# A change to a kernel

A Trainium2 kernel in raw Bass. Each change is traced through the code before it is run; then its result is given, and at the end why.

## The inputs

From the reference program:

~~~python
kernel_name = 'mk_seq_postln_d2_jaxref_r8_ebc5c9'
~~~

The reference program's inputs, by name, type and shape:

~~~text
L0_attn_x: float32 [16, 256, 128]
L0_attn_W_in: float32 [256, 128]
L0_attn_b_in: float32 [256]
L0_attn_conv_w: float32 [256, 1, 4]
L0_attn_conv_b: float32 [256]
L0_attn_W_x: float32 [64, 256]
L0_attn_b_x: float32 [64]
L0_attn_W_dt: float32 [64, 256]
L0_attn_b_dt: float32 [64]
L0_attn_A_log: float32 [64]
L0_attn_D_mat: float32 [64, 256]
L0_attn_W_out: float32 [128, 256]
L0_attn_b_out: float32 [128]
L0_ffn_router_gate: float32 [8, 128]
L0_ffn_w_gate: float32 [8, 512, 128]
L0_ffn_router_up: float32 [8, 128]
L0_ffn_w_up: float32 [8, 512, 128]
L0_ffn_router_down: float32 [8, 512]
L0_ffn_w_down: float32 [8, 128, 512]
L1_attn_ln_gamma: float32 [128]
L1_attn_ln_beta: float32 [128]
L1_attn_W_in: float32 [512, 128]
L1_attn_conv_w: float32 [256, 1, 4]
L1_attn_conv_b: float32 [256]
L1_attn_W_out: float32 [128, 256]
L1_attn_A: float32 [16, 16]
L1_attn_Bm: float32 [16, 256]
L1_attn_Cm: float32 [16, 256]
L1_ffn_Wqkv: float32 [6, 128, 3072]
L1_ffn_q_scale: float32 [6, 64]
L1_ffn_k_scale: float32 [6, 64]
L1_ffn_Wo: float32 [6, 1024, 128]
L1_ffn_ln_g: float32 [6, 128]
L1_ffn_ln_b: float32 [6, 128]
L1_ffn_W1: float32 [6, 128, 682]
L1_ffn_b1: float32 [6, 682]
L1_ffn_W2: float32 [6, 341, 128]
L1_ffn_b2: float32 [6, 128]
~~~

## The kernel

This version passes the check below. Parts that the changes do not touch are left out, as marked.

~~~python
from contextlib import ExitStack
import numpy as np
import concourse.bass as bass
from concourse import mybir
F32 = mybir.dt.float32
BF16 = mybir.dt.bfloat16
I32 = mybir.dt.int32
U32 = mybir.dt.uint32
ALU = mybir.AluOpType
ACT = mybir.ActivationFunctionType
AX = mybir.AxisListType
NSEQ, L, D, P = 16, 256, 128, 128
T = L // P
# ... lines 14 to 17 left out
NE, FI = 8, 512
CF = FI // P
DEPTH, HEADS, HD, WIN = 6, 16, 64, 32
NW = L // WIN
NG = 4
# ... lines 23 to 25 left out
EPS = 1e-5
ROUNDS = 3
RS = 1 + 4 * ROUNDS
VRS = 3 + 3 * ROUNDS
MAGIC = float(0x5F3759DF)
class Steps:
    def __init__(self, ctx, nc, name, steps):
        self.sem = ctx.enter_context(nc.semaphore(name))
        self.index, k = {}, 0
        for s in steps.split():
            s, _, m = s.partition("*")
            k += int(m or 1)
            self.index[s] = k
        self.per = k
    def passed(self, n):
        return n * self.per
    def at(self, step, n, back=0):
        return n * self.per + (self.index[step] - back)
def later(n):
    return not isinstance(n, int) or n > 0
def each_sequence(eng, body):
    body(0)
    with eng.Fori(1, NSEQ) as s:
        body(s)
def at_rest(eng):
    eng.nop(nofuse=True)
def newton_rsqrt(eng, st, n, step, y, var, h, t):
    def own(k):
        count = st.at(step, n, RS - k)
        if not isinstance(count, int) or count > 0:
            eng.wait_ge(st.sem, count)
            at_rest(eng)
    own(0)
    eng.tensor_scalar(h, var, -0.5, 0.0, ALU.mult, ALU.add).then_inc(st.sem, 1)
    for r in range(ROUNDS):
        if r:
            own(1 + 4 * r)
        eng.tensor_tensor(t, y, y, ALU.mult).then_inc(st.sem, 1)
        own(2 + 4 * r)
        eng.tensor_tensor(t, t, h, ALU.mult).then_inc(st.sem, 1)
        own(3 + 4 * r)
        eng.tensor_scalar(t, t, 1.0, 1.5, ALU.mult, ALU.add).then_inc(st.sem, 1)
        own(4 + 4 * r)
        eng.tensor_tensor(y, y, t, ALU.mult).then_inc(st.sem, 1)
def vector_rsqrt(v, st, n, step, y, var, h, t):
    def own(k):
        v.wait_ge(st.sem, st.at(step, n, VRS - k))
    own(0)
    v.tensor_scalar(y.bitcast(I32), var.bitcast(I32), 1, None, ALU.logical_shift_right).then_inc(st.sem, 1)
    v.tensor_scalar(h, var, -0.5, None, ALU.mult).then_inc(st.sem, 1)
    own(1)
    v.tensor_scalar(y.bitcast(I32), y.bitcast(I32), -1.0, MAGIC, ALU.mult, ALU.add).then_inc(st.sem, 1)
    for r in range(ROUNDS):
        own(3 + 3 * r)
        v.tensor_tensor(t, y, y, ALU.mult).then_inc(st.sem, 1)
        own(4 + 3 * r)
        v.tensor_tensor(t, t, h, ALU.mult).then_inc(st.sem, 1)
        own(5 + 3 * r)
        v.scalar_tensor_tensor(y, t, 1.5, y, ALU.add, ALU.mult).then_inc(st.sem, 1)
def layernorm_stats(v, st, n, src, stats, mv, step_in):
    for t in range(T):
        v.bn_stats(stats[:, t, :], src(t)).then_inc(st.sem, 1)
    v.wait_ge(st.sem, st.at(step_in + "bn", n))
    at_rest(v)
    for t in range(T):
        v.bn_aggr(mv[:, t, :], stats[:, t, :]).then_inc(st.sem, 1)
def rsqrt_seed(v, st, n, pre, var, bits):
    v.tensor_scalar(bits, var, 1, None, ALU.logical_shift_right).then_inc(st.sem, 1)
    v.wait_ge(st.sem, st.at(pre + "sh", n))
    v.tensor_scalar(bits, bits, -1.0, MAGIC, ALU.mult, ALU.add).then_inc(st.sem, 1)
def program(nc, I, out):
    top = ExitStack()
    with top:
        X = top.enter_context(nc.sbuf_tensor("X", [P, NSEQ, T, D], F32))
        ident = top.enter_context(nc.sbuf_tensor("ident", [P, P], F32))
# ... lines 101 to 104 left out
def tools(nc):
    ctx = ExitStack()
    def sb(name, shape, dt=F32):
        return ctx.enter_context(nc.sbuf_tensor(name, shape, dt))
    def ps(name, shape, dt=F32):
        return ctx.enter_context(nc.psum_tensor(name, shape, dt))
    return ctx, sb, ps
def ssm_phase(nc, I, X, ident):
    ctx, sb, ps = tools(nc)
    with ctx:
# ... lines 115 to 131 left out
        xst = sb("a_xst", [P, 2, L])
# ... lines 133 to 141 left out
        stats = sb("a_stats", [P, T, 6])
        mv = sb("a_mv", [P, T, 2])
        ve = sb("a_ve", [P, T])
        y = sb("a_y", [P, T])
        h = sb("a_h", [P, T])
        tt = sb("a_t", [P, T])
# ... lines 148 to 150 left out
        pu = ps("a_pu", [S0, 512])
        pz = ps("a_pz", [P, 512])
        loaded = ctx.enter_context(nc.semaphore("a_loaded"))
# ... lines 154 to 159 left out
        va = Steps(ctx, nc, "a_va", "pre rel wx om dbx scan res bn*2 ag*2 ve sh sd out*2")
        aa = Steps(ctx, nc, "a_aa", "xpad abs exp ln dA")
        ga = Steps(ctx, nc, "a_ga", f"stage rs*{RS}")
        LOADS = 11
        block = ctx.enter_context(nc.Block())
        @block.sync
        def _(e):
            for dst, src in [(ident[:, :], I["ident"]), (win[:, :, :], I["a_win"]), (wxd[:, :, :], I["a_wxd"]),
                             (cw[:, :, :], I["a_cw"]), (bias_in[:, :, :], I["a_bias_in"]), (svec[:, :], I["a_svec"]),
                             (dmt[:, :, :], I["a_dmt"]), (wot[:, :, :], I["a_wot"]), (bout[:, :], I["a_bout"]),
                             (ind[:, :], I["ind"]), (ones[:, :], I["ones"])]:
                e.dma_start(dst, src).then_inc(loaded, 16)
            e.dma_start(X[:, :, :, :], I["x"]).then_inc(xl, 16)
        @block.gpsimd
        def _(e):
            e.memset(xpad[:, :, 0:TAPS - 1], 0.0).then_inc(gset, 1)
            e.wait_ge(xl, 16)
            def sequence(s):
                if later(s):
                    e.wait_ge(pe.sem, pe.passed(s))
                at_rest(e)
                e.tensor_copy(xst[:, 0, :], X[:, s, :, :].rearrange("p t d -> p (t d)")).then_inc(ga.sem, 1)
                e.wait_ge(va.sem, va.at("sd", s))
                at_rest(e)
                newton_rsqrt(e, ga, s, "rs", y[:, :], ve[:, :], h[:, :], tt[:, :])
            each_sequence(e, sequence)
        @block.vector
        def _(e):
            e.wait_ge(loaded, 16 * LOADS)
            for c in range(CI):
                for k in range(TAPS):
                    e.tensor_scalar(scaled[:, c, k, :], wxd[:, c, :], cw[:, c, k:k + 1], None, ALU.mult).then_inc(vset, 1)
                e.tensor_scalar(bsc[:, c, 0:TAPS], cw[:, c, :], bias_in[:, c, 0:1], None, ALU.mult).then_inc(vset, 1)
# ... lines 193 to 197 left out
            e.tensor_copy(wzo[:, :], pf[0:S0, 0:D]).then_inc(vset, 1)
            e.wait_ge(aset, 1)
            e.tensor_scalar(aneg[:, 0:1], ealog[:, :], -1.0, None, ALU.mult).then_inc(vset, 1)
            e.wait_ge(vset, CI * (TAPS + 2) + 4)
            e.reciprocal(aneg[:, 1:2], aneg[:, 0:1]).then_inc(vset, 1)
            e.wait_ge(vset, CI * (TAPS + 2) + 5)
            def sequence(s):
                e.wait_ge(pe.sem, pe.at("u", s))
                if later(s):
                    e.wait_ge(aa.sem, aa.passed(s))
                e.tensor_scalar(pre[:, 0, :], pu[:, 0:L], svec[:, 0:1], None, ALU.add).then_inc(va.sem, 1)
                e.wait_ge(aa.sem, aa.at("ln", s))
                e.scalar_tensor_tensor(dt_[:, :], pre[:, 0, :], 0.0, pre[:, 3, :], ALU.max, ALU.add).then_inc(va.sem, 1)
                e.tensor_scalar(wx[:, :], pu[:, L:2 * L], svec[:, 1:2], aneg[:, 1:2], ALU.add, ALU.mult).then_inc(va.sem, 1)
                e.wait_ge(aa.sem, aa.at("dA", s))
                e.tensor_scalar(om[:, :], dA[:, :], -1.0, 1.0, ALU.mult, ALU.add).then_inc(va.sem, 1)
                e.wait_ge(va.sem, va.at("om", s))
                e.tensor_tensor(dbx[:, :], om[:, :], wx[:, :], ALU.mult).then_inc(va.sem, 1)
                e.wait_ge(va.sem, va.at("dbx", s))
                e.tensor_tensor_scan(z[:, 0, :], dA[:, :], dbx[:, :], 0.0, ALU.mult, ALU.add).then_inc(va.sem, 1)
                e.wait_ge(pe.sem, pe.at("y", s))
                e.tensor_tensor(res[:, :, :], X[:, s, :, :], pz[:, 0:L].rearrange("p (t d) -> p t d", t=T), ALU.add)\
                    .then_inc(va.sem, 1)
                e.wait_ge(va.sem, va.at("res", s))
                layernorm_stats(e, va, s, lambda t: res[:, t, :], stats, mv, "")
                e.wait_ge(va.sem, va.at("ag", s))
                e.tensor_scalar(ve[:, :], mv[:, :, 1], EPS, None, ALU.add).then_inc(va.sem, 1)
                e.wait_ge(va.sem, va.at("ve", s))
                rsqrt_seed(e, va, s, "", ve[:, :].bitcast(I32), y[:, :].bitcast(I32))
                e.wait_ge(ga.sem, ga.at("rs", s))
                for t in range(T):
                    e.tensor_scalar(X[:, s, t, :], res[:, t, :], mv[:, t, 0:1], y[:, t:t + 1], ALU.subtract, ALU.mult)\
                        .then_inc(va.sem, 1)
            each_sequence(e, sequence)
        @block.scalar
        def _(e):
            e.wait_ge(loaded, 16 * LOADS)
            e.activation(ealog[:, :], svec[:, 2:3], ACT.Exp).then_inc(aset, 1)
            e.wait_ge(gset, 1)
            e.wait_ge(vset, CI * (TAPS + 2) + 5)
            def sequence(s):
                e.wait_ge(pe.sem, pe.at("xt", s))
                e.activation(xpad[:, 0, TAPS - 1:], px[:, 0:L], ACT.Copy).then_inc(aa.sem, 1)
                e.wait_ge(va.sem, va.at("pre", s))
                e.activation(pre[:, 1, :], pre[:, 0, :], ACT.Abs).then_inc(aa.sem, 1)
                e.wait_ge(aa.sem, aa.at("abs", s))
                e.activation(pre[:, 2, :], pre[:, 1, :], ACT.Exp, scale=-1.0).then_inc(aa.sem, 1)
                e.wait_ge(aa.sem, aa.at("exp", s))
                e.activation(pre[:, 3, :], pre[:, 2, :], ACT.Ln, bias=1.0).then_inc(aa.sem, 1)
                e.wait_ge(va.sem, va.at("rel", s))
                e.activation(dA[:, :], dt_[:, :], ACT.Exp, scale=aneg[:, 0:1]).then_inc(aa.sem, 1)
            each_sequence(e, sequence)
        @block.tensor
        def _(e):
            e.wait_ge(loaded, 16 * LOADS)
            e.wait_ge(vset, CI * (TAPS + 2))
            for k in range(TAPS):
                for c in range(CI):
                    e.matmul(pf[:, k * P:(k + 1) * P], win[:, c, :], scaled[:, c, k, :], start=c == 0, stop=c == CI - 1)
            for c in range(CI):
                m = e.matmul(pb[:, 0:2 * S0], bsc[:, c, :], wxd[:, c, :], start=c == 0, stop=c == CI - 1)
            m.then_inc(pset, 1)
            e.wait_ge(vset, CI * (TAPS + 2) + 2)
            for c in range(CI):
                m = e.matmul(pf[0:S0, 0:D], dmt[:, c, :], wot[:, c, :], start=c == 0, stop=c == CI - 1)
            m.then_inc(pset, 1)
            e.wait_ge(vset, CI * (TAPS + 2) + 3)
            def sequence(s):
                e.wait_ge(ga.sem, ga.at("stage", s))
                if later(s):
                    e.wait_ge(aa.sem, aa.passed(s))
                for t in range(T):
                    m = e.transpose(px[:, t * P:(t + 1) * P], xst[:, 0, t * P:(t + 1) * P], ident[:, :])
                m.then_inc(pe.sem, 1)
                e.wait_ge(aa.sem, aa.at("xpad", s))
                for a in range(2):
                    o = pu[:, a * L:(a + 1) * L]
                    for k in range(TAPS):
                        e.matmul(o, fused[:, k, a * S0:(a + 1) * S0], xpad[:, 0, k:k + L], start=k == 0, stop=False)
                    m = e.matmul(o, beta[:, a * S0:(a + 1) * S0], ind[:, :], start=False, stop=True)
                m.then_inc(pe.sem, 1)
                e.wait_ge(va.sem, va.at("scan", s))
                for t in range(T):
                    o = pz[:, t * P:(t + 1) * P]
                    e.matmul(o, z[:, 0, t * P:(t + 1) * P], wzo[:, :], start=True, stop=False)
                    m = e.matmul(o, ones[:, :], bout[:, :], start=False, stop=True)
                m.then_inc(pe.sem, 1)
            each_sequence(e, sequence)
def moe_phase(nc, I, X, ident):
    ctx, sb, ps = tools(nc)
    with ctx:
        wg = sb("b_wg", [P, NE, FI])
        wu = sb("b_wu", [P, NE, FI])
        wd = sb("b_wd", [P, CF, NE * D])
# ... lines 292 to 298 stand in the diff
        ix = sb("b_ix", [P, 3 * T, 8], U32)
        ixf = sb("b_ixf", [P, 3 * T, 8])
        df = sb("b_df", [P, 3 * T])
        ex = sb("b_ex", [P, 3 * T])
        sm = sb("b_sm", [P, 3 * T])
        pr = sb("b_pr", [P, 2, 3 * T])
        oh = sb("b_oh", [P, 3 * T, NE])
# ... lines 306 to 313 stand in the diff
        mv = sb("b_mv", [P, T, 2])
        ve = sb("b_ve", [P, T])
# ... lines 316 to 334 stand in the diff
                             (wg[:, :, :], I["b_wg"]), (wu[:, :, :], I["b_wu"]), (wd[:, :, :], I["b_wd"])]:
# ... lines 336 to 476 stand in the diff
    with ctx:
        winT = sb("c_winT", [P, 2 * DI])
        winu = sb("c_winu", [P, CI, D])
        cwb = sb("c_cwb", [P, TAPS, DI])
        cvb = sb("c_cvb", [P, CI])
        gb = sb("c_gb", [P, 2])
        wot = sb("c_wot", [P, CI, D])
        am = sb("c_am", [S1, NK, 2, S1])
        bmT = sb("c_bmT", [P, CI, S1])
        cm = sb("c_cm", [S1, DI])
        wc = sb("c_wc", [P, TAPS, DI])
        bw = sb("c_bw", [P, S1])
        xh = sb("c_xh", [P, T, D])
        xn = sb("c_xn", [P, TAPS - 1 + L])
        sg = sb("c_sg", [P, CI, L])
        sz = sb("c_sz", [P, CI, L])
        st = [sb("c_st0", [S1, L]), sb("c_st1", [S1, L])]
        yT = sb("c_yT", [P, CI, L])
        res = sb("c_res", [P, T, D])
        stats = sb("c_stats", [P, T, 6])
        mv = sb("c_mv", [P, 2, T, 2])
        ve = sb("c_ve", [P, 2, T])
        y = sb("c_y", [P, 2, T])
        h = sb("c_h", [P, T])
        tt = sb("c_t", [P, T])
        px = ps("c_px", [P, 512])
        pc = ps("c_pc", [P, CI, L])
        pz = ps("c_pz", [P, CI, L])
        pst = [ps("c_ps0", [S1, 512]), ps("c_ps1", [S1, 512])]
        pk = ps("c_pk", [P, CI, L])
        po = ps("c_po", [P, 512])
        loaded = ctx.enter_context(nc.semaphore("c_loaded"))
        vset = ctx.enter_context(nc.semaphore("c_vset"))
        pset = ctx.enter_context(nc.semaphore("c_pset"))
        gset = ctx.enter_context(nc.semaphore("c_gset"))
        pe = Steps(ctx, nc, "c_pe", f"xt v conv z dbl*{NK} k y")
        va = Steps(ctx, nc, "c_va", f"Ibn*2 Iag*2 Ive Ish Isd xh*2 v0 hd*{NK} ad*{NK} kc ky res bn*2 ag*2 ve sh sd out*2"
                   .replace(f"hd*{NK} ad*{NK}", " ".join(f"hd{k} ad{k}" for k in range(NK))))
        aa = Steps(ctx, nc, "c_aa", "xn sg*2 sz")
        ga = Steps(ctx, nc, "c_ga", f"Irs*{RS} rs*{RS}")
        LOADS = 9
        block = ctx.enter_context(nc.Block())
        @block.sync
        def _(e):
            for dst, src in [(winT[:, :], I["c_winT"]), (winu[:, :, :], I["c_winu"]),
                             (cwb[:, :, :], I["c_cw"].to_broadcast([P, TAPS, DI])),
                             (cvb[:, :], I["c_cvb"]), (gb[:, :], I["c_gb"]), (wot[:, :, :], I["c_wot"]),
                             (am[:, 0, :, :], I["c_am"]), (bmT[:, :, :], I["c_bmT"]), (cm[:, :], I["c_cm"])]:
                e.dma_start(dst, src).then_inc(loaded, 16)
        @block.gpsimd
        def _(e):
            e.memset(xn[:, 0:TAPS - 1], 0.0).then_inc(gset, 1)
            def sequence(s):
                e.wait_ge(va.sem, va.at("Isd", s))
                at_rest(e)
                newton_rsqrt(e, ga, s, "Irs", y[:, 0, :], ve[:, 0, :], h[:, :], tt[:, :])
                e.wait_ge(va.sem, va.at("sd", s))
                e.wait_ge(ga.sem, ga.at("Irs", s))
                at_rest(e)
                newton_rsqrt(e, ga, s, "rs", y[:, 1, :], ve[:, 1, :], h[:, :], tt[:, :])
            each_sequence(e, sequence)
        @block.vector
        def _(e):
            e.wait_ge(loaded, 16 * LOADS)
            for k in range(TAPS):
                e.tensor_tensor(wc[:, k, :], winT[:, 0:DI], cwb[:, k, :], ALU.mult).then_inc(vset, 1)
# ... lines 543 to 548 left out
            def sequence(s):
                layernorm_stats(e, va, s, lambda t: X[:, s, t, :], stats, mv[:, 0, :, :], "I")
                e.wait_ge(va.sem, va.at("Iag", s))
                e.tensor_scalar(ve[:, 0, :], mv[:, 0, :, 1], EPS, None, ALU.add).then_inc(va.sem, 1)
                e.wait_ge(va.sem, va.at("Ive", s))
                rsqrt_seed(e, va, s, "I", ve[:, 0, :].bitcast(I32), y[:, 0, :].bitcast(I32))
                e.wait_ge(ga.sem, ga.at("Irs", s))
                for t in range(T):
                    e.tensor_scalar(xh[:, t, :], X[:, s, t, :], mv[:, 0, t, 0:1], y[:, 0, t:t + 1], ALU.subtract, ALU.mult)\
                        .then_inc(va.sem, 1)
                e.wait_ge(pe.sem, pe.at("v", s))
                e.tensor_copy(st[0][:, :], po[0:S1, 0:L]).then_inc(va.sem, 1)
                for k in range(NK):
                    a, b, d = st[k % 2], st[(k + 1) % 2], 1 << k
# ... lines 563 to 565 left out
                    e.tensor_tensor(b[:, d:L], pst[k % 2][:, 0:L - d], a[:, d:L], ALU.add).then_inc(va.sem, 1)
                e.wait_ge(aa.sem, aa.at("sg", s))
                e.wait_ge(pe.sem, pe.at("k", s))
                e.tensor_tensor(yT[:, :, :], pk[:, :, :], sg[:, :, :], ALU.add).then_inc(va.sem, 1)
                e.wait_ge(va.sem, va.at("kc", s))
                e.wait_ge(aa.sem, aa.at("sz", s))
                e.tensor_tensor(yT[:, :, :], yT[:, :, :], sz[:, :, :], ALU.mult).then_inc(va.sem, 1)
                e.wait_ge(pe.sem, pe.at("y", s))
                e.scalar_tensor_tensor(res[:, :, :], X[:, s, :, :], 2.0, po[:, 0:L].rearrange("p (t d) -> p t d", t=T),
                                       ALU.mult, ALU.add).then_inc(va.sem, 1)
                e.wait_ge(va.sem, va.at("res", s))
                layernorm_stats(e, va, s, lambda t: res[:, t, :], stats, mv[:, 1, :, :], "")
                e.wait_ge(va.sem, va.at("ag", s))
                e.tensor_scalar(ve[:, 1, :], mv[:, 1, :, 1], EPS, None, ALU.add).then_inc(va.sem, 1)
                e.wait_ge(va.sem, va.at("ve", s))
                rsqrt_seed(e, va, s, "", ve[:, 1, :].bitcast(I32), y[:, 1, :].bitcast(I32))
                e.wait_ge(ga.sem, ga.at("rs", s))
                for t in range(T):
                    e.tensor_scalar(X[:, s, t, :], res[:, t, :], mv[:, 1, t, 0:1], y[:, 1, t:t + 1], ALU.subtract, ALU.mult)\
# ... lines 585 to 587 left out
        def _(e):
            e.wait_ge(loaded, 16 * LOADS)
            e.wait_ge(gset, 1)
            def sequence(s):
                e.wait_ge(pe.sem, pe.at("xt", s))
                e.activation(xn[:, TAPS - 1:], px[:, 0:L], ACT.Identity, bias=gb[:, 1:2], scale=gb[:, 0:1]).then_inc(aa.sem, 1)
                e.wait_ge(pe.sem, pe.at("conv", s))
                for c in range(CI):
                    e.activation(sg[:, c, :], pc[:, c, :], ACT.Silu, bias=cvb[:, c:c + 1]).then_inc(aa.sem, 1)
                e.wait_ge(pe.sem, pe.at("z", s))
                e.activation(sz[:, :, :], pz[:, :, :], ACT.Sigmoid).then_inc(aa.sem, 1)
            each_sequence(e, sequence)
        @block.tensor
        def _(e):
            e.wait_ge(loaded, 16 * LOADS)
# ... lines 603 to 611 left out
            def sequence(s):
# ... lines 613 to 616 left out
                e.wait_ge(aa.sem, aa.at("xn", s))
# ... lines 618 to 640 left out
def transformer_phase(nc, I, X, ident, out):
    ctx, sb, ps = tools(nc)
    ORDER = [1, 3, 5, 7, 0, 2, 4, 6]
    N = HEADS * HD
    with ctx:
# ... lines 646 to 671 left out
        V = [sb(f"V{i}", [P, T, 2, N]) for i in range(2)]
        mx = sb("mx", [P, NG, NW])
        sm = sb("sm", [P, NG, NW])
# ... lines 675 to 680 left out
        stats = sb("stats", [P, T, 6])
        mv = sb("mv", [P, T, 2])
        ve = sb("ve", [P, T])
# ... lines 684 to 700 left out
        sem = {k: ctx.enter_context(nc.semaphore(k)) for k in
               ("const_loaded", "wqkv_loaded", "wo_loaded", "mlp_loaded", "rows_loaded", "v_setup", "g_setup",
                "tables", "v_shifted", "end_v", "stored")}
# ... lines 704 to 708 left out
        va = Steps(ctx, nc, "dve_a", f"rd0 rd1 mn0 nw0*{VRS} qn0 qn1 cs0 sn0*2 cs1 sn1*2 rd2 rd3 mn1 nw1*{VRS} "
                   "qn2 cs2 sn2*2 qn3 cs3 sn3*2")
        ga = Steps(ctx, nc, "pool_a", "st ad0 ad1 ad2 ad3")
# ... lines 712 to 718 left out
        block = ctx.enter_context(nc.Block())
        layer0 = {}
        def passes(run, eng):
# ... lines 722 to 742 left out
            last = DEPTH * NSEQ
# ... lines 744 to 746 left out
        def _(e):
            for dst, src in [(tab[:, :, :, :], I["tab"]), (mask[:, :], I["mask"]), (ones[:, :], I["ones"])]:
                e.dma_start(dst, src).then_inc(sem["const_loaded"], 16)
# ... lines 750 to 760 left out
            def run(A, B, C):
# ... lines 762 to 785 left out
            e.wait_ge(sem["end_v"], 4 + 3 * NSEQ * T)
            e.dma_start(out, X[:, :, :, :]).then_inc(sem["stored"], 16)
            e.wait_ge(sem["stored"], 16)
        @block.gpsimd
        def _(e):
# ... lines 791 to 795 left out
            def run(A, B, C):
                if A:
                    n, s, par, l = A
                    if not layer0["now"]:
                        e.wait_ge(vc.sem, vc.at("add", n - NSEQ))
                    if later(n):
                        e.wait_ge(pa.sem, pa.at("xt", n - 1))
# ... lines 803 to 808 left out
                        e.wait_ge(pc.sem, pc.at("xt", n - 1))
                    at_rest(e)
                    e.tensor_copy(yin[:, :], X[:, s, :, :].rearrange("p t d -> p (t d)")).then_inc(gc.sem, 1)
                def add(u):
# ... lines 813 to 819 left out
                    e.wait_ge(vc.sem, vc.at("sd", C[0]))
# ... lines 821 to 831 left out
        def _(e):
# ... lines 833 to 839 left out
            def run(A, B, C):
# ... lines 841 to 913 left out
                        e.wait_ge(vc.sem, vc.at("ag", c))
                        e.tensor_scalar(ve[:, :], mv[:, :, 1], EPS, None, ALU.add).then_inc(vc.sem, 1)
                        e.wait_ge(vc.sem, vc.at("ve", c))
# ... lines 917 to 919 left out
                        e.wait_ge(gc.sem, gc.at("rs", C[0]))
# ... lines 921 to 961 left out
            e.wait_ge(vc.sem, vc.at("add", DEPTH * NSEQ - 1))
            e.tensor_tensor(X0[:, :, :, :], X0[:, :, :, :], X[:, :, :, :], ALU.add).then_inc(ev, 1)
            e.wait_ge(ev, 1)
            xf = X0[:, :, :, :].rearrange("p s t d -> p (s t) d")
# ... lines 966 to 981 left out
        def _(e):
            e.wait_ge(sem["g_setup"], 6)
            def run(A, B, C):
                def copy_m(kind, u):
                    if A:
                        n, s, par, l = A
                        for i, half in enumerate("ab"):
# ... lines 989 to 992 left out
                            if kind == "v":
                                dst, src = V[par][:, u, 0, i * 512:(i + 1) * 512], pM[i][:, :]
                            else:
# ... lines 996 to 998 left out
                                src = pM[i][:, :].rearrange("p (c t) -> p c t", c=4)
# ... lines 1000 to 1031 left out
                    e.wait_ge(pa.sem, pa.at("xt", A[0]))
# ... lines 1033 to 1038 left out
                    e.wait_ge(pc.sem, pc.at("xt", C[0]))
# ... lines 1040 to 1070 left out
        def _(e):
# ... lines 1072 to 1079 left out
            def run(A, B, C):
# ... lines 1081 to 1091 left out
                    e.wait_ge(ga.sem, ga.at("st", n))
# ... lines 1093 to 1190 left out
                    e.wait_ge(gc.sem, gc.at("st", c))
                    if later(c):
                        e.wait_ge(vc.sem, vc.at("add", c - 1))
# ... lines 1194 to 1200 left out
                    e.wait_ge(sc.sem, sc.at("sh", c))
# ... lines 1202 to 1266 left out
def layout(i):
# ... lines 1268 to 1314 left out
    a["iota"] = np.tile(np.arange(NE, dtype=f), (P, 1))
# ... lines 1316 to 1338 left out
    I = {k: nc.dram_tensor("in_" + k, v.shape, mybir.dt.from_np(v.dtype), kind="ExternalInput").ap() for k, v in arrays.items()}
# ... lines 1340 to 1343 left out
~~~

## The check

Each version is built for the chip and then run in the instruction-level simulator with its race detector on. The run must end, and the outputs must be finite and agree with the reference within bounds. A version can fail by a data race, a semaphore race, a deadlock, NaN or inf, wrong values, a read of memory that it has not written, or a refusal by the build. The simulator fills memory that was never written with NaN and refuses most reads of bytes that still belong to an earlier tile.

## Change 1, to the kernel above

~~~diff
--- before.py
+++ after.py
@@ -292,7 +292,7 @@
         rgu = sb("b_rgu", [P, 2 * NE])
         rd = sb("b_rd", [P, CF, NE])
         iota = sb("b_iota", [P, NE])
-        xst = sb("b_xst", [P, L])
+        xst = [sb(f"b_xst{i}", [P, L]) for i in range(2)]
         xT = sb("b_xT", [P, L])
         lg = sb("b_lg", [P, 3 * T, NE])
         mx = sb("b_mx", [P, 3 * T, 8])
@@ -306,8 +306,8 @@
         o2 = sb("b_o2", [P, 3 * T, NE])
         cb = sb("b_cb", [P, 3 * T, NE])
         xc = sb("b_xc", [P, T, 2 * NE, D])
-        xcT = sb("b_xcT", [P, 2 * NE, L])
-        sig = sb("b_sig", [P, CF, L])
+        xcT = [sb(f"b_xcT{i}", [P, 2 * NE, L]) for i in range(2)]
+        sig = sb("b_sig", [P, CF * L])
         it = sb("b_it", [P, CF, L])
         acc = sb("b_acc", [P, T, D])
         stats = sb("b_stats", [P, T, 6])
@@ -316,19 +316,30 @@
         y = sb("b_y", [P, T])
         h = sb("b_h", [P, T])
         tt = sb("b_t", [P, T])
-        pg = ps("b_pg", [P, CF, L])
-        pu = ps("b_pu", [P, CF, L])
-        pd = ps("b_pd", [P, NE, D])
+        pg = ps("b_pg", [P, CF * L])
+        pu = ps("b_pu", [P, CF * L])
+        pd = ps("b_pd", [P, NE * D])
         pm = [ps("b_pm0", [P, 512]), ps("b_pm1", [P, 512])]
+        pdown = [pg, pd]
         loaded = ctx.enter_context(nc.semaphore("b_loaded"))
-        pe = Steps(ctx, nc, "b_pe", "xt lg ct*16 g u ld d*2")
-        route = "mx{0}*{1} ix{0}*{1} xf{0} df{0} sm{0} p0{0} p1{0} oh{0}*{1} o2{0}*{1} cb{0}"
-        va = Steps(ctx, nc, "b_va", "lc " + route.format("g", 2 * T) + f" xc*{T * 2 * NE} gu ldc "
-                   + route.format("d", T) + f" acc*{T * NE} bn*2 ag*2 ve sh sd out*2")
-        aa = Steps(ctx, nc, "b_aa", "xT exg ctc*16 sig exd")
-        ga = Steps(ctx, nc, "b_ga", f"stage rs*{RS}")
+        route = "mx*{0} ix*{0} xf df sm p0 p1 oh*{0} o2*{0} cb"
+        pr_ = Steps(ctx, nc, "b_pe_r", f"xt lg ct*{2 * NE}")
+        vr = Steps(ctx, nc, "b_dve_r", "lc " + route.format(2 * T) + f" xc*{T * 2 * NE}")
+        ar = Steps(ctx, nc, "b_act_r", f"xT ex ctc*{2 * NE}")
+        gr = Steps(ctx, nc, "b_pool_r", "st")
+        pm_ = Steps(ctx, nc, "b_pe_m", f"g*{CF} u ld d0 d1")
+        vm = Steps(ctx, nc, "b_dve_m", "gu lc " + route.format(T) + f" acc0*{NE} acc1*{NE} bn*2 ag*2 ve nw*{VRS} out*2")
+        am_ = Steps(ctx, nc, "b_act_m", f"sig*{CF} ex")
         LOADS = 6
         block = ctx.enter_context(nc.Block())
+        def passes(run, eng):
+            run((0, 0), None)
+            run((1, 1), (0, 0))
+            with eng.Fori(0, (NSEQ - 2) // 2) as i:
+                for p in range(2):
+                    n = 2 * i + (2 + p)
+                    run((n, p), (n - 1, 1 - p))
+            run(None, (NSEQ - 1, 1))
         @block.sync
         def _(e):
             for dst, src in [(rgu[:, :], I["b_rgu"]), (iota[:, :], I["iota"]), (rd[:, :, :], I["b_rd"]),
@@ -336,141 +347,195 @@
                 e.dma_start(dst, src).then_inc(loaded, 16)
         @block.gpsimd
         def _(e):
-            def sequence(s):
-                if later(s):
-                    e.wait_ge(pe.sem, pe.passed(s))
-                if later(s):
-                    e.wait_ge(va.sem, va.passed(s))
+            def run(R, M):
+                if R:
+                    n, p = R
+                    if not isinstance(n, int) or n >= 2:
+                        e.wait_ge(vm.sem, vm.at("acc1", n - 2))
+                        at_rest(e)
+                    e.tensor_copy(xst[p][:, :], X[:, n, :, :].rearrange("p t d -> p (t d)")).then_inc(gr.sem, 1)
+            passes(run, e)
+        @block.vector
+        def _(e):
+            e.wait_ge(loaded, 16 * LOADS)
+            def top2(st, act, n, a, b):
+                e.wait_ge(st.sem, st.at("lc", n))
                 at_rest(e)
-                e.tensor_copy(xst[:, :], X[:, s, :, :].rearrange("p t d -> p (t d)")).then_inc(ga.sem, 1)
-                e.wait_ge(va.sem, va.at("sd", s))
+                for j in range(a, b):
+                    e.max(mx[:, j, :], lg[:, j, :]).then_inc(st.sem, 1)
+                e.wait_ge(st.sem, st.at("mx", n))
                 at_rest(e)
-                newton_rsqrt(e, ga, s, "rs", y[:, :], ve[:, :], h[:, :], tt[:, :])
-            each_sequence(e, sequence)
-        def top2(e, s, q, a, b):
-            at_rest(e)
-            for j in range(a, b):
-                e.max(mx[:, j, :], lg[:, j, :]).then_inc(va.sem, 1)
-            e.wait_ge(va.sem, va.at("mx" + q, s))
-            at_rest(e)
-            for j in range(a, b):
-                e.max_index(ix[:, j, :], mx[:, j, :], lg[:, j, :]).then_inc(va.sem, 1)
-            e.wait_ge(va.sem, va.at("ix" + q, s))
-            e.tensor_copy(ixf[:, a:b, :], ix[:, a:b, :]).then_inc(va.sem, 1)
-            e.tensor_tensor(df[:, a:b], mx[:, a:b, 1], mx[:, a:b, 0], ALU.subtract).then_inc(va.sem, 1)
-            e.wait_ge(aa.sem, aa.at("ex" + q, s))
-            e.tensor_scalar(sm[:, a:b], ex[:, a:b], 1.0, None, ALU.add).then_inc(va.sem, 1)
-            e.wait_ge(va.sem, va.at("sm" + q, s))
-            e.reciprocal(pr[:, 0, a:b], sm[:, a:b]).then_inc(va.sem, 1)
-            e.wait_ge(va.sem, va.at("p0" + q, s))
-            e.tensor_tensor(pr[:, 1, a:b], pr[:, 0, a:b], ex[:, a:b], ALU.mult).then_inc(va.sem, 1)
-            e.wait_ge(va.sem, va.at("p1" + q, s))
-            for j in range(a, b):
-                e.tensor_scalar(oh[:, j, :], iota[:, :], ixf[:, j, 0:1], pr[:, 0, j:j + 1], ALU.is_equal, ALU.mult)\
-                    .then_inc(va.sem, 1)
-            for j in range(a, b):
-                e.tensor_scalar(o2[:, j, :], iota[:, :], ixf[:, j, 1:2], pr[:, 1, j:j + 1], ALU.is_equal, ALU.mult)\
-                    .then_inc(va.sem, 1)
-            e.wait_ge(va.sem, va.at("o2" + q, s))
-            e.tensor_tensor(cb[:, a:b, :], oh[:, a:b, :], o2[:, a:b, :], ALU.add).then_inc(va.sem, 1)
-            e.wait_ge(va.sem, va.at("cb" + q, s))
-        @block.vector
+                for j in range(a, b):
+                    e.max_index(ix[:, j, :], mx[:, j, :], lg[:, j, :]).then_inc(st.sem, 1)
+                e.wait_ge(st.sem, st.at("ix", n))
+                e.tensor_copy(ixf[:, a:b, :], ix[:, a:b, :]).then_inc(st.sem, 1)
+                e.tensor_tensor(df[:, a:b], mx[:, a:b, 1], mx[:, a:b, 0], ALU.subtract).then_inc(st.sem, 1)
+                e.wait_ge(act.sem, act.at("ex", n))
+                e.tensor_scalar(sm[:, a:b], ex[:, a:b], 1.0, None, ALU.add).then_inc(st.sem, 1)
+                e.wait_ge(st.sem, st.at("sm", n))
+                e.reciprocal(pr[:, 0, a:b], sm[:, a:b]).then_inc(st.sem, 1)
+                e.wait_ge(st.sem, st.at("p0", n))
+                e.tensor_tensor(pr[:, 1, a:b], pr[:, 0, a:b], ex[:, a:b], ALU.mult).then_inc(st.sem, 1)
+                e.wait_ge(st.sem, st.at("p1", n))
+                for j in range(a, b):
+                    e.tensor_scalar(oh[:, j, :], iota[:, :], ixf[:, j, 0:1], pr[:, 0, j:j + 1], ALU.is_equal, ALU.mult)\
+                        .then_inc(st.sem, 1)
+                for j in range(a, b):
+                    e.tensor_scalar(o2[:, j, :], iota[:, :], ixf[:, j, 1:2], pr[:, 1, j:j + 1], ALU.is_equal, ALU.mult)\
+                        .then_inc(st.sem, 1)
+                e.wait_ge(st.sem, st.at("o2", n))
+                e.tensor_tensor(cb[:, a:b, :], oh[:, a:b, :], o2[:, a:b, :], ALU.add).then_inc(st.sem, 1)
+                e.wait_ge(st.sem, st.at("cb", n))
+            def run(R, M):
+                if R:
+                    n, p = R
+                    e.wait_ge(pr_.sem, pr_.at("lg", n))
+                    e.tensor_copy(lg[:, 0:2 * T, :], pm[1][:, 0:2 * T * NE].rearrange("p (j n) -> p j n", n=NE))\
+                        .then_inc(vr.sem, 1)
+                    top2(vr, ar, n, 0, 2 * T)
+                    for x in range(2 * NE):
+                        for t in range(T):
+                            j = 2 * t + x // NE
+                            e.tensor_scalar(xc[:, t, x, :], xst[p][:, t * D:(t + 1) * D], cb[:, j, x % NE:x % NE + 1],
+                                            None, ALU.mult).then_inc(vr.sem, 1)
+                if M:
+                    m, p = M
+                    e.wait_ge(am_.sem, am_.at("sig", m))
+                    e.wait_ge(pm_.sem, pm_.at("u", m))
+                    e.tensor_tensor(it[:, :, :].rearrange("p c l -> p (c l)"), pu[:, :], sig[:, :], ALU.mult).then_inc(vm.sem, 1)
+                    e.wait_ge(pm_.sem, pm_.at("ld", m))
+                    e.tensor_copy(lg[:, 2 * T:3 * T, :], pm[1][:, 0:T * NE].rearrange("p (j n) -> p j n", n=NE))\
+                        .then_inc(vm.sem, 1)
+                    top2(vm, am_, m, 2 * T, 3 * T)
+                    for t in range(T):
+                        e.wait_ge(pm_.sem, pm_.at(f"d{t}", m))
+                        for x in range(NE):
+                            if x:
+                                e.wait_ge(vm.sem, vm.at(f"acc{t}", m, NE - x))
+                            e.scalar_tensor_tensor(acc[:, t, :], pdown[t][:, x * D:(x + 1) * D], cb[:, 2 * T + t, x:x + 1],
+                                                   acc[:, t, :] if x else xst[p][:, t * D:(t + 1) * D],
+                                                   ALU.mult, ALU.add).then_inc(vm.sem, 1)
+                    e.wait_ge(vm.sem, vm.at("acc1", m))
+                    layernorm_stats(e, vm, m, lambda t: acc[:, t, :], stats, mv, "")
+                    e.wait_ge(vm.sem, vm.at("ag", m))
+                    e.tensor_scalar(ve[:, :], mv[:, :, 1], EPS, None, ALU.add).then_inc(vm.sem, 1)
+                    vector_rsqrt(e, vm, m, "nw", y[:, :], ve[:, :], h[:, :], tt[:, :])
+                    e.wait_ge(vm.sem, vm.at("nw", m))
+                    for t in range(T):
+                        e.tensor_scalar(X[:, m, t, :], acc[:, t, :], mv[:, t, 0:1], y[:, t:t + 1], ALU.subtract, ALU.mult)\
+                            .then_inc(vm.sem, 1)
+            passes(run, e)
+        @block.scalar
+        def _(e):
+            def run(R, M):
+                if R:
+                    n, p = R
+                    e.wait_ge(pr_.sem, pr_.at("xt", n))
+                    e.activation(xT[:, :], pm[0][:, 0:L], ACT.Copy).then_inc(ar.sem, 1)
+                    e.wait_ge(vr.sem, vr.at("df", n))
+                    e.activation(ex[:, 0:2 * T], df[:, 0:2 * T], ACT.Exp).then_inc(ar.sem, 1)
+                if M:
+                    m, q = M
+                    for j in range(CF):
+                        e.wait_ge(pm_.sem, pm_.at("g", m, CF - 1 - j))
+                        if j == 0 and later(m):
+                            e.wait_ge(vm.sem, vm.at("gu", m - 1))
+                        e.activation(sig[:, j * L:(j + 1) * L], pg[:, j * L:(j + 1) * L], ACT.Silu).then_inc(am_.sem, 1)
+                if R:
+                    for x in range(2 * NE):
+                        e.wait_ge(pr_.sem, pr_.at("ct", n, 2 * NE - 1 - x))
+                        e.activation(xcT[p][:, x, :], pm[x % 2][:, 0:L], ACT.Copy).then_inc(ar.sem, 1)
+                if M:
+                    e.wait_ge(vm.sem, vm.at("df", m))
+                    e.activation(ex[:, 2 * T:3 * T], df[:, 2 * T:3 * T], ACT.Exp).then_inc(am_.sem, 1)
+            passes(run, e)
+        @block.tensor
         def _(e):
             e.wait_ge(loaded, 16 * LOADS)
-            def sequence(s):
-                e.wait_ge(pe.sem, pe.at("lg", s))
-                e.tensor_copy(lg[:, 0:2 * T, :], pm[1][:, 0:2 * T * NE].rearrange("p (j n) -> p j n", n=NE)).then_inc(va.sem, 1)
-                e.wait_ge(va.sem, va.at("lc", s))
-                top2(e, s, "g", 0, 2 * T)
-                for t in range(T):
-                    for r in range(2):
-                        for n in range(NE):
-                            if t == 0 and r == 0 and n == 0:
-                                if later(s):
-                                    e.wait_ge(pe.sem, pe.passed(s))
-                            j = 2 * t + r
-                            e.tensor_scalar(xc[:, t, r * NE + n, :], xst[:, t * D:(t + 1) * D], cb[:, j, n:n + 1],
-                                            None, ALU.mult).then_inc(va.sem, 1)
-                e.wait_ge(aa.sem, aa.at("sig", s))
-                e.wait_ge(pe.sem, pe.at("u", s))
-                e.tensor_tensor(it[:, :, :], pu[:, :, :], sig[:, :, :], ALU.mult).then_inc(va.sem, 1)
-                e.wait_ge(pe.sem, pe.at("ld", s))
-                e.tensor_copy(lg[:, 2 * T:3 * T, :], pm[1][:, 0:T * NE].rearrange("p (j n) -> p j n", n=NE)).then_inc(va.sem, 1)
-                e.wait_ge(va.sem, va.at("ldc", s))
-                top2(e, s, "d", 2 * T, 3 * T)
-                for t in range(T):
-                    e.wait_ge(pe.sem, pe.at("d", s, T - 1 - t))
-                    for n in range(NE):
-                        src = xst[:, t * D:(t + 1) * D] if n == 0 else acc[:, t, :]
-                        if n:
-                            e.wait_ge(va.sem, va.at("acc", s, T * NE - t * NE - n))
-                        e.scalar_tensor_tensor(acc[:, t, :], pd[:, n, :], cb[:, 2 * T + t, n:n + 1], src,
-                                               ALU.mult, ALU.add).then_inc(va.sem, 1)
-                e.wait_ge(va.sem, va.at("acc", s))
-                layernorm_stats(e, va, s, lambda t: acc[:, t, :], stats, mv, "")
-                e.wait_ge(va.sem, va.at("ag", s))
-                e.tensor_scalar(ve[:, :], mv[:, :, 1], EPS, None, ALU.add).then_inc(va.sem, 1)
-                e.wait_ge(va.sem, va.at("ve", s))
-                rsqrt_seed(e, va, s, "", ve[:, :].bitcast(I32), y[:, :].bitcast(I32))
-                e.wait_ge(ga.sem, ga.at("rs", s))
-                for t in range(T):
-                    e.tensor_scalar(X[:, s, t, :], acc[:, t, :], mv[:, t, 0:1], y[:, t:t + 1], ALU.subtract, ALU.mult)\
-                        .then_inc(va.sem, 1)
-            each_sequence(e, sequence)
-        @block.scalar
-        def _(e):
-            def sequence(s):
-                e.wait_ge(pe.sem, pe.at("xt", s))
-                e.activation(xT[:, :], pm[0][:, 0:L], ACT.Copy).then_inc(aa.sem, 1)
-                e.wait_ge(va.sem, va.at("dfg", s))
-                e.activation(ex[:, 0:2 * T], df[:, 0:2 * T], ACT.Exp).then_inc(aa.sem, 1)
-                for n in range(2 * NE):
-                    e.wait_ge(pe.sem, pe.at("ct", s, 2 * NE - 1 - n))
-                    e.activation(xcT[:, n, :], pm[n % 2][:, 0:L], ACT.Copy).then_inc(aa.sem, 1)
-                e.wait_ge(pe.sem, pe.at("g", s))
-                e.activation(sig[:, :, :], pg[:, :, :], ACT.Silu).then_inc(aa.sem, 1)
-                e.wait_ge(va.sem, va.at("dfd", s))
-                e.activation(ex[:, 2 * T:3 * T], df[:, 2 * T:3 * T], ACT.Exp).then_inc(aa.sem, 1)
-            each_sequence(e, sequence)
-        @block.tensor
-        def _(e):
-            e.wait_ge(loaded, 16 * LOADS)
-            def sequence(s):
-                e.wait_ge(ga.sem, ga.at("stage", s))
-                for t in range(T):
-                    m = e.transpose(pm[0][:, t * P:(t + 1) * P], xst[:, t * P:(t + 1) * P], ident[:, :])
-                m.then_inc(pe.sem, 1)
-                e.wait_ge(aa.sem, aa.at("xT", s))
-                for t in range(T):
-                    m = e.matmul(pm[1][:, t * 2 * NE:(t + 1) * 2 * NE], xT[:, t * P:(t + 1) * P], rgu[:, :], start=True, stop=True)
-                m.then_inc(pe.sem, 1)
-                for n in range(2 * NE):
-                    e.wait_ge(va.sem, va.at("xc", s))
-                    if n >= 2:
-                        e.wait_ge(aa.sem, aa.at("ctc", s, 2 * NE + 1 - n))
-                    for t in range(T):
-                        m = e.transpose(pm[n % 2][:, t * P:(t + 1) * P], xc[:, t, n, :], ident[:, :])
-                    m.then_inc(pe.sem, 1)
-                for r, (w, o) in enumerate(((wg, pg), (wu, pu))):
-                    e.wait_ge(aa.sem, aa.at("ctc", s, NE * (1 - r)))
-                    for j in range(CF):
-                        for n in range(NE):
-                            m = e.matmul(o[:, j, :], w[:, n, j * P:(j + 1) * P], xcT[:, r * NE + n, :], start=n == 0, stop=n == NE - 1)
-                    m.then_inc(pe.sem, 1)
-                e.wait_ge(va.sem, va.at("gu", s))
-                for t in range(T):
-                    for j in range(CF):
-                        m = e.matmul(pm[1][:, t * NE:(t + 1) * NE], it[:, j, t * P:(t + 1) * P], rd[:, j, :], start=j == 0, stop=j == CF - 1)
-                m.then_inc(pe.sem, 1)
-                for t in range(T):
-                    if t:
-                        e.wait_ge(va.sem, va.at("acc", s, (T - t) * NE))
-                    for b in range(2):
-                        for j in range(CF):
-                            m = e.matmul(pd[:, 4 * b:4 * b + 4, :].rearrange("p n d -> p (n d)"), it[:, j, t * P:(t + 1) * P],
-                                         wd[:, j, b * 512:(b + 1) * 512], start=j == 0, stop=j == CF - 1)
-                    m.then_inc(pe.sem, 1)
-            each_sequence(e, sequence)
+            def run(R, M):
+                def r_xt():
+                    if R:
+                        n, p = R
+                        e.wait_ge(gr.sem, gr.at("st", n))
+                        if later(n):
+                            e.wait_ge(ar.sem, ar.at("ctc", n - 1))
+                        for t in range(T):
+                            m = e.transpose(pm[0][:, t * P:(t + 1) * P], xst[p][:, t * P:(t + 1) * P], ident[:, :])
+                        m.then_inc(pr_.sem, 1)
+                def r_lg():
+                    if R:
+                        n, p = R
+                        e.wait_ge(ar.sem, ar.at("xT", n))
+                        if not isinstance(n, int) or n >= 2:
+                            e.wait_ge(vm.sem, vm.at("lc", n - 2))
+                        for t in range(T):
+                            m = e.matmul(pm[1][:, t * 2 * NE:(t + 1) * 2 * NE], xT[:, t * P:(t + 1) * P], rgu[:, :],
+                                         start=True, stop=True)
+                        m.then_inc(pr_.sem, 1)
+                def r_ct(a, b):
+                    if R:
+                        n, p = R
+                        for x in range(a, b):
+                            e.wait_ge(vr.sem, vr.at("xc", n, T * (2 * NE - 1 - x)))
+                            if x >= 2:
+                                e.wait_ge(ar.sem, ar.at("ctc", n, 2 * NE + 1 - x))
+                            for t in range(T):
+                                m = e.transpose(pm[x % 2][:, t * P:(t + 1) * P], xc[:, t, x, :], ident[:, :])
+                            m.then_inc(pr_.sem, 1)
+                def m_experts(r, a, b):
+                    if M:
+                        m, p = M
+                        w, o = ((wg, pg), (wu, pu))[r]
+                        if a == 0:
+                            if r == 0:
+                                e.wait_ge(ar.sem, ar.at("ctc", m))
+                                if later(m):
+                                    e.wait_ge(vm.sem, vm.at("acc0", m - 1))
+                            elif later(m):
+                                e.wait_ge(vm.sem, vm.at("gu", m - 1))
+                        for j in range(a, b):
+                            for x in range(NE):
+                                last = e.matmul(o[:, j * L:(j + 1) * L], w[:, x, j * P:(j + 1) * P], xcT[p][:, r * NE + x, :],
+                                                start=x == 0, stop=x == NE - 1)
+                            if r == 0 or j == CF - 1:
+                                last.then_inc(pm_.sem, 1)
+                def m_ld():
+                    if M:
+                        m, p = M
+                        e.wait_ge(vm.sem, vm.at("gu", m))
+                        if R:
+                            e.wait_ge(ar.sem, ar.at("ctc", R[0]))
+                        for t in range(T):
+                            for j in range(CF):
+                                last = e.matmul(pm[1][:, t * NE:(t + 1) * NE], it[:, j, t * P:(t + 1) * P], rd[:, j, :],
+                                                start=j == 0, stop=j == CF - 1)
+                        last.then_inc(pm_.sem, 1)
+                def m_down(t):
+                    if M:
+                        m, p = M
+                        if t and later(m):
+                            e.wait_ge(vm.sem, vm.at("acc1", m - 1))
+                        for b in range(2):
+                            for j in range(CF):
+                                last = e.matmul(pdown[t][:, b * 512:(b + 1) * 512], it[:, j, t * P:(t + 1) * P],
+                                                wd[:, j, b * 512:(b + 1) * 512], start=j == 0, stop=j == CF - 1)
+                        last.then_inc(pm_.sem, 1)
+                r_xt()
+                m_experts(0, 0, 2)
+                r_lg()
+                m_experts(0, 2, 4)
+                m_experts(1, 0, 1)
+                r_ct(0, 4)
+                m_experts(1, 1, 2)
+                r_ct(4, 8)
+                m_experts(1, 2, 3)
+                r_ct(8, 12)
+                m_experts(1, 3, 4)
+                r_ct(12, 16)
+                m_ld()
+                m_down(0)
+                m_down(1)
+            passes(run, e)
 def ssm2_phase(nc, I, X, ident):
     ctx, sb, ps = tools(nc)
     NK = 8
~~~

### Trace

1. The diff, in order.
- `xst` and `xcT` become pairs. `sig` is flattened to `[P, CF*L]`.
- `pg`, `pu` and `pd` are flattened. `pdown = [pg, pd]` sends token tile 0's down product to `pg`.
- The steps split into routing semaphores (`pr_`, `vr`, `ar`, `gr`) and expert semaphores (`pm_`, `vm`, `am_`). `g` counts 4 per sequence.
- `passes` overlaps routing of n with experts of n-1.
- Pool keeps only staging. Vector takes over the rsqrt.
- Scalar reads `pg` in four pieces. Tensor interleaves `ct` groups with expert groups.

2. Space and geometry. `pg`, `pu` and `pd` hold 1024 fp32 each, two banks apiece. With `pm[0]` and `pm[1]` that makes 8 banks. Each 256-column expert output stays in one bank: j=0,1 in bank 0 of `pg`, and j=2,3 in bank 1. The down writes are 512 columns, exactly one bank. SBUF grows by 17 KiB on the two pairs. The large tiles (X 16, three weights 48, xc 16, xcT 32, sig and it 8 KiB) leave wide room.

3. Trips of `passes`: (0,0)/None, (1,1)/(0,0), then i=0..6 gives n=2..15 with m=n-1, and last None/(15,1). Every n and every m occurs once, with parity n%2. No slot mismatch.

4. Is `xst[p]` overwritten too early? Pool waits `vm.at("acc1", n - 2)`. By then Vector's last residual read of `xst[p]` is complete. Its `xc` reads are earlier, and Tensor's `xt` transposes of n-2 lie behind `acc1` through the route chain. For n=0,1 the two slots are fresh. Pool reads `X[:, n]` long before Vector's `out` for n, which follows `st`, `xt`, `lg`. Closed.

5. Is single `xc` overwritten while transposes of n-1 run? Vector waits `pr_.at("lg", n)`, which Tensor reaches after all `ct` of n-1. The Trainium skill's TensorE page states that matmuls start and complete in program order, so this wait covers those reads. For x=0 the transpose waits with back=30, thus `xc` count 2, both t tiles. For x=15 it waits for all 32. Closed.

6. `xcT[p]` at n is written after `ct(n)`, which follows all experts of n-2 on Tensor. The experts read after `ar.at("ctc", m)`. The `pm` banks: `ct` x=2 waits back=15, the first `ctc`; x=15 waits back=2, the fourteenth, which read `pm[1]`. `r_xt` waits all `ctc(n-1)`. `r_lg` waits `vm` `lc(n-2)`, the last reader of the `ld` result. `m_ld` waits `ctc` of the current R. All close.

7. `pg` reuse. `m_down(0)` follows `gu(m)`, which follows all `sig(m)`, so Scalar has left `pg`. Next experts wait `acc0(m-1)`. `pd` waits `acc1(m-1)`. `pu` waits `gu(m-1)`. `sig` waits `gu(m-1)`. `it` is rewritten after `u(m)`, later than `d1(m-1)` on Tensor. Closed by those waits.

8. Counts. `vr` is 1 + (4+4+1+1+1+1+1+4+4+1) + 32 = 55, matching the increments. `nw` needs 12: two, one, then nine. `own(0)` gives back=12, the `ve` value; `own(1)` covers the shift; `own(3)` covers seed and h. `acc0` at x=1 uses back=7, the first accumulate. `y` is written before `nw` reads it. Ex slices are disjoint, and `ex` is rewritten only after a newer `df`. Each counter has one incrementing engine. No semaphore fault appears.

9. Can the queues block in a circle? Scalar runs xT(n), ex(n), sig(m), ctc(n), ex(m). Tensor finishes all four `g` before it needs `ctc(n)`. Vector finishes R without needing `sig`: only `lg`, `ex` and staging. Then `gu(m)` needs `u(m)`, issued before `r_ct(12,16)` whose `ctc` Scalar can supply. Progress holds.

10. Is Scalar's piecewise read of `pg` ordered with Tensor's writes to the same bank? The lines are `e.wait_ge(pm_.sem, pm_.at("g", m, CF - 1 - j))` and, on Tensor, `if r == 0 or j == CF - 1: last.then_inc(pm_.sem, 1)`. For j=0 the wait is back=3: one expert block done. Tensor goes straight on to j=1, columns 256 to 511, the same 2 KiB bank over the same partitions. The bytes are disjoint but the bank is not.

11. Does anything else order them? With R present, Scalar first does ex(n), which needs `df(n)`, hence `lg(n)`, issued after `m_experts(0, 0, 2)`. So bank 0 is finished in those passes. For bank 1, j=2 is read at `g` count 3 while j=3 is written by `m_experts(0, 2, 4)`. That order is not enforced; only Vector's long routing work makes an overlap unlikely.

12. The last pass, `run(None, (15, 1))`, has no routing. Tensor waits `ctc(15)` and `acc0(14)`, then writes j=0. Scalar has done ex(14) before `acc0(14)` and waits `gu(14)`, already past. It sits at the `g` wait, value 15*per+1. When that arrives it reads `pg[:, 0:256]` while Tensor runs eight fp32 matmuls into `pg[:, 256:512]`. Nothing holds Tensor. The skill's PSUM page says a TensorE write and a ScalarE read on one bank and quadrant collide even at disjoint columns, and that guarding must be by bank.

13. Weighing. Byte hazards, counts, slots and liveness close. The remaining fault is the bank conflict on `pg`: unordered at j=2 in ordinary passes, and practically bound to overlap in the final pass at j=0. The forecast is a failure by a PSUM bank conflict. The doubt is whether the detector reports disjoint columns of one bank.

Verdict before the run: it fails with a data race (chance of passing: 35 in 100).

### Result

The version failed with a data race.

~~~text
PsumBankConflict: PSUM bank conflict (core 0): Activation READ(b_pg) and the earlier PE WRITE(b_pg) both use PSUM bank 1, partitions 0-31, and nothing orders them: the earlier instruction is PE instruction #340 and engine Activation is only synchronized with PE instructions through #332.
Prior Instruction I-1880 :  PE Matmult out=[dt.float32@b_pg_set+768:[[1024, 128], [1, 256]]] in=[dt.float32@b_xcT0_set+1792:[[4096, 128], [1, 256]], dt.float32@b_wg_set+3968:[[4096, 128], [1, 128]]] start_tensor_calc=False stop_tensor_calc=True tile_size=(128, 128) tile_position=(0, 0)  update:S[b_pe_m]++1
Current Instruction I-1499 : ACT Activation wait:S[b_pe_m]>=3 out=[dt.float32@b_sig_set+512:[[1024, 128], [1, 256]]] in=[dt.float32@b_pg_set+512:[[1024, 128], [1, 256]], 0, 1, 0] func=ActivationFunctionType.Silu  update:S[b_act_m]++1
~~~

## Trying a fix

Step 11 found it at j=2: the Activation waits `b_pe_m` >= 3 for sequence 0 and reads `b_pg` from 512, ordered through PE #332, while #340 ends the j=3 block at 768 in bank 1. Step 12's j=0 overlap in bank 0 needs the same cure.

~~~diff
--- before.py
+++ after.py
@@ -438,5 +438,5 @@
                     m, q = M
                     for j in range(CF):
-                        e.wait_ge(pm_.sem, pm_.at("g", m, CF - 1 - j))
+                        e.wait_ge(pm_.sem, pm_.at("g", m, CF - 1 - (j | 1)))
                         if j == 0 and later(m):
                             e.wait_ge(vm.sem, vm.at("gu", m - 1))
~~~

Pieces 0 and 1 now wait for `g` count 2, pieces 2 and 3 for count 4, so each `pg` bank is fully written before Scalar reads it. Tensor issues all four `g` blocks without needing `sig` of that sequence, so no circle arises. `m_down(0)` still follows `gu`, and no count or tile changes. The `pm`, `pu` and `pd` handoffs appear closed by bank too; a hidden second fault remains a small risk. Chance of passing: 90 in 100.

The patched version passed the check.

The run confirms that waiting for `g` counts 2 and 4 removes the reported conflict; the patched version was not run on a chip. The patch cures the fault and adds no more order than the banks need. It gives up Scalar's read of piece 0 beside block 1, and of piece 2 beside block 3. The four `g` increments and four activations stay, and bank 0 can still be read while bank 1 is written.

## Why change 1 failed

The deciding rule is in the message and on the Trainium skill's PSUM page: PSUM must be guarded by bank and quadrant, not by bytes. Before the change, a single `g` increment after all `CF` blocks protected Scalar's one read of `pg`.

A chip would be harmed wherever the accesses overlap in time: the page measured the collision error, and mostly wrong read data, for such a pair. This kernel on a chip: not run.

The trace in hindsight. The forecast was right. Steps 10 and 11 decided it, and what they say of the order holds.

Step 11's "makes an overlap unlikely" is a timing guess that no run shows, and so is step 13's "practically bound to overlap". Step 12's final-pass case at j=0 follows from the code, but the checker objected already at m=0, in an ordinary pass. The patched version does not have that case, since piece 0 now waits for `g` count 2, which follows block j=1.

The result settles step 13's doubt: the detector does report disjoint columns of one bank.

To carry over. When a wait on a PSUM result is split into finer pieces so that another engine can start early, check every matmul into the same 2 KiB bank and the same 32-partition quadrants, not just those into the columns being read. Each must come before the count that the piece waits for, or before another wait that the reading engine has already passed (as `df(n)` orders bank 0 in step 11), or must itself be held back until the read is done.
